# A change to a kernel

A Trainium2 kernel in raw Bass. Each change is traced through the code before it is run; then its result is given, and at the end why.

## The inputs

From the reference program:

~~~python
kernel_name = 'mk_adaln_ffn_d2_seqx_r4_0d8ace'
~~~

The reference program's inputs, by name, type and shape:

~~~text
x: float32 [128, 64, 1024]
itok_B_0_15: int32 [128]
itok_B_6_15: int32 [128]
L0_cond_weights: float32 [16, 64, 64]
L0_ffn_W_base: float32 [1024, 1024]
L0_ffn_b_base: float32 [1024]
L0_ffn_W_router: float32 [8, 1024]
L0_ffn_A: float32 [8, 16, 1024]
L0_ffn_B: float32 [8, 1024, 16]
L1_cond_base_weight: float32 [1024, 1024]
L1_cond_base_bias: float32 [1024]
L1_cond_lora_A_w: float32 [32, 16, 1024]
L1_cond_lora_B_w: float32 [32, 1024, 16]
L1_ffn_weight: float32 [1024, 1024]
L1_ffn_bias: float32 [1024]
L1_ffn_input_scale: float32 [1]
L1_ffn_weight_scale: float32 [1]
~~~

## The kernel

This version passes the check below. Parts that the changes do not touch are left out, as marked.

~~~python
from contextlib import ExitStack
from itertools import zip_longest
import numpy as np
import concourse.bass as bass
from concourse import mybir
F32 = mybir.dt.float32
F32R = mybir.dt.float32r
BF16 = mybir.dt.bfloat16
U32 = mybir.dt.uint32
I32 = mybir.dt.int32
ALU = mybir.AluOpType
ACT = mybir.ActivationFunctionType
AXIS = mybir.AxisListType
P = 128
BATCH, CH, D = 128, 64, 1024
TILES = BATCH * CH // P
PER_TILE = P // CH
KC = D // P
HALF = 512
EXPERTS, RANK = 8, 16
ER = EXPERTS * RANK
LORA_SCALE = 2.0
LORAS = 32
LR = PER_TILE * RANK
G0_START = (0, 392, 776)
G0_WIDTH = (392, 384, 384)
G0_OUT = (ER + EXPERTS, 0, 0)
G0_COL = (0, 256, 640)
W0_COLS = ER + EXPERTS + D
G1_BASE = (320, 352, 352)
G1_COL = (0, 320, 672)
G1_AT = tuple(LR + c for c in G1_COL)
W1_COLS = LR + D
STACK = 3 * LR + 2
ROUND_C = 1.5 * 2.0 ** 20
MIN_NORMAL = 2.0 ** -6
OVERFLOW_C = float(np.float32(2.0 ** 127 / 235.0))
PREP_TILES = 18
WQ_TILES = range(2, 18)
WQ_A_TILE = 2
WQ_COLS = 256
WQ_PIECES = D * D // P // WQ_COLS
WQ_STEPS = 7
POOL_PIECES_A_TILE = 3
def wq_pieces(t):
    first = WQ_A_TILE * (t - WQ_TILES[0])
    return range(first, min(first + WQ_A_TILE, WQ_PIECES)) if t in WQ_TILES else ()
def build(nc, x, ids0, ids1, wc, m0, b0, b_base, w1t, base_bias, a1, b1, wf, bias2, s_in, s_w, out):
    x_t = x.rearrange("b c t -> (b c) t").rearrange("(n p) t -> n p t", p=P)
    out_t = out.rearrange("b c t -> (b c) t").rearrange("(n p) t -> n p t", p=P)
    x1_dram = nc.dram_tensor("x1_scratch", (TILES, P, D), F32, kind="Internal").ap()
    x1t_dram = nc.dram_tensor("x1t_scratch", (TILES, P, D), F32, kind="Internal").ap()
    a1_dram = nc.dram_tensor("a1_split", (LORAS, P, 2 * KC * RANK), F32, kind="Internal").ap()
    b1_dram = nc.dram_tensor("b1_split", (LORAS * RANK, 2, D), F32, kind="Internal").ap()
    b1_ids = b1_dram.rearrange("(i r) s n -> i r s n", r=RANK)
    with ExitStack() as whole:
        def sb(name, shape, dt, stack=whole):
            return stack.enter_context(nc.sbuf_tensor(name, shape, dt))
        def sem(name):
            return whole.enter_context(nc.semaphore(name))
        bank_g = whole.enter_context(nc.psum_tensor("bank_g", [P, 3, 512], F32))
        bank_t = whole.enter_context(nc.psum_tensor("bank_t", [P, 2, 512], F32))
        bank_f = whole.enter_context(nc.psum_tensor("bank_f", [P, 2, 512], F32))
# ... lines 64 to 70 left out
        ids1_sb = sb("ids1_sb", [1, BATCH], I32)
        s_in_sb = sb("s_in_sb", [P, 1], F32)
        s_w_sb = sb("s_w_sb", [P, 1], F32)
        inv_in = sb("inv_in", [P, 1], F32)
        inv_w = sb("inv_w", [P, 1], F32)
        s_out = sb("s_out", [P, 1], F32)
# ... lines 77 to 84 left out
        s_const = sem("s_const")
        mask_set = sem("mask_set")
        ones_set = sem("ones_set")
        s_scale = sem("s_scale")
        with ExitStack() as p1:
# ... lines 90 to 92 left out
            b0l = sb("b0l", [P, D], F32R, p1)
            x1_blocks = sb("x1_blocks", [P, D], F32, p1)
            wbd = sb("wbd", [P, 2, P], F32, p1)
            b_base_sb = sb("b_base_sb", [P, D], F32, p1)
            hw = sb("hw", [P, ER], F32, p1)
            hw_parts = sb("hw_parts", [P, 2, ER], F32, p1)
            hwt = sb("hwt", [P, 2, P], F32R, p1)
            wq_val = sb("wq_val", [P, 2, WQ_COLS], F32, p1)
            wq_pow = sb("wq_pow", [P, WQ_COLS], F32, p1)
            wq_nan = wq_pow[:, :].bitcast(BF16)[:, 0:WQ_COLS]
            negmax = sb("negmax", [P, 1], F32, p1)
            esum = sb("esum", [P, 1], F32, p1)
            rsum = sb("rsum", [P, 1], F32, p1)
            top_sum = sb("top_sum", [P, 1], F32, p1)
            top_inv = sb("top_inv", [P, 1], F32, p1)
            expo = sb("expo", [P, EXPERTS], F32, p1)
            probs = sb("probs", [P, 2 * EXPERTS], F32, p1)
            sorted8 = sb("sorted8", [P, 8], F32, p1)
            to_replace = sb("to_replace", [P, 8], F32, p1)
            without_top = sb("without_top", [P, 2 * EXPERTS], F32, p1)
            top_probs = sb("top_probs", [P, EXPERTS], F32, p1)
            wq_raw = wq[:, :, :].rearrange("p k n -> p (k n)").bitcast(F32).rearrange("p (q n) -> p q n", n=HALF)
            stage = [wq_raw[:, q, :] for q in range(KC)]
            stage += [x1buf[:, q // 2, (q % 2) * HALF:(q % 2 + 1) * HALF] for q in range(4)]
            slots = len(stage)
            x_loaded = [sem(f"x_loaded{b}") for b in range(2)]
            wc_loaded = [sem(f"wc_loaded{b}") for b in range(2)]
            stage_loaded = [sem(f"stage_loaded{q}") for q in range(slots)]
            w0_hi = sem("w0_hi")
            w0_lo = sem("w0_lo")
            b_base_loaded = sem("b_base_loaded")
            wbd_zeroed = sem("wbd_zeroed")
            st_ps = [sem(f"st_ps{h}") for h in range(2)]
            hi_done = [sem(f"hi_done{h}") for h in range(2)]
            lo_done = [sem(f"lo_done{h}") for h in range(2)]
            h_ps = sem("h_ps")
            negmax_done = sem("negmax_done")
            exp_done = sem("exp_done")
            rsum_done = sem("rsum_done")
            probs_done = sem("probs_done")
# ... lines 133 to 140 left out
            hw_hi_done = sem("hw_hi_done")
            hw_lo_done = sem("hw_lo_done")
            hwt_done = [sem(f"hwt_done{e}") for e in range(2)]
            acc_ps = [sem(f"acc_ps{g}") for g in range(3)]
            xb_done = sem("xb_done")
            x1_done = [sem(f"x1_done{g}") for g in range(3)]
            blocks_done = sem("blocks_done")
            blocks_stored = sem("blocks_stored")
            x1_stored = [sem(f"x1_stored{b}") for b in range(2)]
            pool_loaded = [sem(f"pool_loaded{b}") for b in range(2)]
            pool_hi = sem("pool_hi")
            pool_lo = sem("pool_lo")
            split_stored = sem("split_stored")
            wq_loaded = [sem(f"wq_loaded{b}") for b in range(2)]
            wq_step = sem("wq_step")
            w0_units = [("w", g, k) for g in range(2) for k in range(KC)]
            w0_units += [("b", h, 0) for h in range(2)]
            w0_units += [("w", 2, k) for k in range(KC)]
            w0_need = (KC, 2 * KC, len(w0_units))
            def w0_places(unit):
                kind, g, k = unit
                if kind == "b":
                    cols = slice(g * HALF, (g + 1) * HALF)
                    return b0[:, cols], HALF, b0h[:, cols], b0l[:, cols]
                cols = slice(G0_START[g], G0_START[g] + G0_WIDTH[g])
                return m0[k * P:(k + 1) * P, cols], G0_WIDTH[g], w0h[:, k, cols], w0l[:, k, cols]
            pool_units = [("A", u, 0) for u in range(LORAS // 4)]
            pool_units += [("B", r, h) for r in range(LORAS * RANK // P) for h in range(2)]
            tables = len(pool_units)
            pool_units += [("W", k, g) for k in range(KC) for g in range(3)]
            def pool_places(n):
                kind, u, v = pool_units[n]
                if kind == "A":
                    src = a1[4 * u:4 * u + 4].rearrange("i p c -> p i c")
                    to = [a1_dram[4 * u:4 * u + 4, :, s * P:(s + 1) * P].rearrange("i p c -> p i c") for s in range(2)]
                elif kind == "B":
                    src = b1[u * P:(u + 1) * P, v * HALF:(v + 1) * HALF]
                    to = [b1_dram[u * P:(u + 1) * P, s, v * HALF:(v + 1) * HALF] for s in range(2)]
                else:
                    cols = slice(G1_AT[v], G1_AT[v] + G1_BASE[v])
                    src = w1t[u * P:(u + 1) * P, G1_COL[v]:G1_COL[v] + G1_BASE[v]]
                    return src, G1_BASE[v], w1h_k[:, u, cols], w1l_k[:, u, cols], None
                cols = slice(n * HALF, (n + 1) * HALF)
                return src, HALF, w1h[:, cols], w1l[:, cols], to
            def pool_pieces(t):
                return range(POOL_PIECES_A_TILE * t, min(POOL_PIECES_A_TILE * (t + 1), len(pool_units)))
            def wq_place(u):
                per = D // WQ_COLS
                return u // per, slice(u % per * WQ_COLS, (u % per + 1) * WQ_COLS)
        with ExitStack() as p2:
# ... lines 191 to 236 left out
            def turned(operand, h):
                return operand[:, h * HALF:(h + 1) * HALF].rearrange("p (k a j) -> p k a j", k=KC // 2, a=4)
            def in_blocks(tile, h):
                ordered = tile.rearrange("p (a k j) -> p k a j", a=4, k=KC)
                return ordered[:, h * KC // 2:(h + 1) * KC // 2]
            moves = [[(a, q) for a in part for q in range(4)] for part in ((0,), (1, 2, 3))]
            def move_hw(engine_move, share):
                for a, q in moves[share]:
                    last = engine_move(hwt[32 * q:32 * q + 32, :, 32 * a:32 * a + 32],
                                       hw_parts[32 * a:32 * a + 32, :, 32 * q:32 * q + 32])
                last.then_inc(hwt_done[share], 1)
            def move_h(engine_move, share):
                for a in sorted({a for a, _ in moves[share]}):
                    for s, part in enumerate((0, 1, 0)):
                        last = engine_move(ht[LR * s:LR * (s + 1), 32 * a:32 * a + 32],
                                           h_parts[32 * a:32 * a + 32, part, :])
                last.then_inc(ht_done[share], 1)
            last_parts = (range(0, G1_COL[2] // P), range(G1_COL[2] // P, KC))
            rqt_last = xbuf[:, 0, 0:D // 2].bitcast(BF16)
        with nc.Block() as block:
            @block.sync
            def _(sp):
# ... lines 259 to 262 left out
                def load_cond(t, b):
                    for j in range(PER_TILE):
                        which = sp.value_load(ids0_sb[0:1, bass.ds(PER_TILE * t + j, 1)], min_val=0, max_val=15)
                        rows = slice(j * CH, (j + 1) * CH)
                        sp.dma_start(wbd[rows, b, rows],
                                     wc[bass.ds(which, 1)].rearrange("a c d -> (a c) d")).then_inc(wc_loaded[b], 16)
                load_cond(0, 0)
                for n, unit in enumerate(w0_units):
                    src, width, _, _ = w0_places(unit)
                    if n >= slots:
                        sp.wait_ge(w0_lo, n - slots + 1)
                    sp.dma_start(stage[n % slots][:, 0:width], src).then_inc(stage_loaded[n % slots], 16)
                    if n == KC - 1:
                        sp.dma_start(b_base_sb[:, :], b_base.partition_broadcast(P)).then_inc(b_base_loaded, 16)
                        sp.dma_start(s_in_sb[:, :], s_in.partition_broadcast(P)).then_inc(s_const, 16)
                        sp.dma_start(s_w_sb[:, :], s_w.partition_broadcast(P)).then_inc(s_const, 16)
                        sp.dma_start(xbuf[:, 1, :], x_t[1]).then_inc(x_loaded[1], 16)
                        load_cond(1, 1)
                sp.dma_start(ids1_sb[:, :], ids1.rearrange("(a n) -> a n", a=1)).then_inc(s_ids, 16)
                def load_pool_piece(n):
                    src, width, _, _, _ = pool_places(n)
                    sp.dma_start(raw[:, n % 2, 0:width], src).then_inc(pool_loaded[n % 2], 16)
                def load_wq_piece(u):
                    k, cols = wq_place(u)
                    sp.dma_start(wq_val[:, u % 2, :], wf[k * P:(k + 1) * P, cols])\
                      .then_inc(wq_loaded[u % 2], 16)
                for n in range(2):
                    load_pool_piece(n)
                    load_wq_piece(n)
                def feed(t):
                    quantized = [*wq_pieces(t - 1)[WQ_A_TILE - 1:], *wq_pieces(t)[:WQ_A_TILE - 1]]
                    for n, u in zip_longest(pool_pieces(t), quantized):
                        feed_pool(n)
                        feed_wq(u)
                def feed_pool(n):
                    if n is not None:
                        sp.wait_ge(pool_lo, n + 1)
                        kind = pool_units[n][0]
                        _, _, hi, lo, to = pool_places(n)
                        if to:
                            for dram, part in zip(to, (hi.bitcast(F32), lo.bitcast(F32))):
                                if kind == "A":
                                    part = part.rearrange("p (i c) -> p i c", i=4)
                                sp.dma_start(dram, part).then_inc(split_stored, 16)
                        if n + 2 < len(pool_units):
                            load_pool_piece(n + 2)
                def feed_wq(u):
                    if u is not None and u + 2 < WQ_PIECES:
                        sp.wait_ge(wq_step, WQ_STEPS * (u + 1))
                        load_wq_piece(u + 2)
                def tile(t, b, more):
                    sp.wait_ge(x1_done[2], t + 1)
                    sp.dma_start(x1_dram[bass.ds(t, 1)].rearrange("a p n -> (a p) n"),
                                 x1buf[:, b, :]).then_inc(x1_stored[b], 16)
                    if more:
                        sp.dma_start(xbuf[:, b, :], x_t[bass.ds(t + 2, 1)].rearrange("a p n -> (a p) n"))\
                          .then_inc(x_loaded[b], 16)
                        load_cond(t + 2, b)
                    sp.wait_ge(blocks_done, t + 1)
                    to = x1t_dram[bass.ds(t, 1)].rearrange("o (q i) (a m) -> a (o i) q m", i=32, a=4)
                    for a in range(4):
                        sp.dma_start(to[a], x1_blocks[32 * a:32 * a + 32, :].rearrange("i (q m) -> i q m", q=4))\
                          .then_inc(blocks_stored, 16)
# ... lines 326 to 331 left out
                def load_turned(t, b):
                    sp.dma_start(xbuf[:, b, :], x1t_dram[bass.ds(t, 1)].rearrange("a p n -> (a p) n"))\
                      .then_inc(turned_loaded[b], 16)
                def load_x1(t, b):
                    sp.dma_start(x1buf[:, b, :], x1_dram[bass.ds(t, 1)].rearrange("a p n -> (a p) n"))\
                      .then_inc(x1_loaded[b], 16)
                def adapter(row, j):
                    return sp.value_load(ids1_sb[0:1, bass.ds(PER_TILE * row + j, 1)], min_val=0, max_val=LORAS - 1)
                def load_a(which, b, j):
                    sp.dma_start(a_raw[:, b, j, :], a1_dram[bass.ds(which, 1)].rearrange("a p c -> (a p) c"))\
                      .then_inc(a_loaded[b], 16)
                def load_b(which, b, j):
                    for s, part in enumerate((0, 0, 1)):
                        row = s * LR + j * RANK
                        sp.dma_start(b_stack[b][row:row + RANK, :].bitcast(F32),
                                     b1_ids[bass.ds(which, 1), :, part, :].rearrange("a r n -> (a r) n"))\
                          .then_inc(b_loaded[b], 16)
                sp.wait_ge(s_ids, 32)
                sp.wait_ge(split_stored, 32 * tables)
                sp.wait_ge(pool_lo, len(pool_units))
                for t in range(2):
                    for j in range(PER_TILE):
# ... lines 354 to 365 left out
                sp.wait_ge(blocks_stored, 64 * TILES)
                sp.dma_start(bias2_sb[:, :], bias2.partition_broadcast(P)).then_inc(bias2_loaded, 16)
                load_x1(1, 1)
                sp.wait_ge(bias_split, 2)
# ... lines 370 to 373 left out
                def store_out(t, b):
                    sp.wait_ge(out_done[1], t + 1)
                    sp.dma_start(out_t[bass.ds(t, 1)].rearrange("a p n -> (a p) n"), obuf[:, b, :])\
                      .then_inc(out_stored[b], 16)
                def turn_rq(to, ks):
                    cols = slice(ks.start * P, ks.stop * P)
                    return sp.dma_start_transpose(to[:, cols].rearrange("p (k n) -> p k n", n=P), rq[:, cols])
                def tile(t, b, first, lag, more):
                    if more >= 1:
                        if not first:
                            sp.wait_ge(r_ps[2], t)
                            sp.wait_ge(slot_done, t)
                        for j in range(PER_TILE):
                            which = adapter(t + 1, j)
                            if not first:
                                load_a(which, 1 - b, j)
                            load_b(which, 1 - b, j)
                    if not first:
                        sp.wait_ge(s_const, 32)
                        sp.wait_ge(rq_done, t)
                        turn_rq(rqt, range(KC)).then_inc(rqt_in, 16)
                    if lag:
                        store_out(t - 2, b)
                    if more == 2:
                        sp.wait_ge(lo_done[1], TILES + t + 1)
                        sp.wait_ge(x1b_done, t + 1)
                        load_turned(t + 2, b)
                        load_x1(t + 2, b)
# ... lines 402 to 407 left out
                tile(TILES - 1, 1, False, True, 0)
                for n, ks in enumerate(last_parts):
                    sp.wait_ge(rq_done, TILES + n)
                    turn_rq(rqt_last, ks).then_inc(rqt_last_in[n], 16)
                store_out(TILES - 2, 0)
                store_out(TILES - 1, 1)
                for b in range(2):
                    sp.wait_ge(out_stored[b], 16 * TILES // 2)
            @block.gpsimd
            def _(pool):
                pool.memset(wbd[:, :, :], 0.0).then_inc(wbd_zeroed, 1)
                pool.memset(ones[:, :], 1.0).then_inc(ones_set, 1)
                pool.wait_ge(b_base_loaded, 16)
                def add_bias(t, b):
                    pool.wait_ge(st_ps[1], t + 1)
                    pool.tensor_tensor(xbuf[:, b, :], xbuf[:, b, :], b_base_sb[:, :], ALU.add).then_inc(xb_done, 1)
                def split(n):
                    _, width, hi, lo, _ = pool_places(n)
                    piece = raw[:, n % 2, 0:width]
                    pool.wait_ge(pool_loaded[n % 2], 16 * (n // 2 + 1))
                    if n == tables:
                        pool.wait_ge(split_stored, 32 * tables)
                    pool.tensor_scalar(hi, piece, 1.0, None, ALU.mult).then_inc(pool_hi, 1)
                    pool.wait_ge(pool_hi, n + 1)
                    pool.tensor_tensor(lo, piece, hi, ALU.subtract).then_inc(pool_lo, 1)
                for t in range(PREP_TILES):
                    add_bias(t, t % 2)
                    for n in pool_pieces(t):
                        split(n)
                with pool.Fori(PREP_TILES, TILES - 1, 2) as i:
                    add_bias(i, 0)
                    add_bias(i + 1, 1)
                one = ones[:, :].unsqueeze(2)
                def fill_slot(t, b, loads):
                    pool.wait_ge(a_loaded[b], 32 * loads)
                    if not (isinstance(t, int) and t == 0):
                        pool.wait_ge(h1_ps, t)
                    for s, w in enumerate((w1h_k, w1l_k)):
                        to = w[:, :, 0:LR].rearrange("p k (j r) -> p j k r", j=PER_TILE)
                        for j in range(PER_TILE):
                            part = a_raw[:, b, j, s * P:(s + 1) * P].rearrange("p (k r) -> p k r", r=RANK)
                            last = pool.tensor_tensor(to[:, j], part, one.to_broadcast([P, KC, RANK]), ALU.mult)
                    last.then_inc(slot_done, 1)
                pool.wait_ge(ones_set, 1)
                fill_slot(0, 0, 1)
                pool.wait_ge(x1_done[2], TILES)
                pool.wait_ge(bias2_loaded, 16)
                def tile(t, b, x1_loads, a_loads, stored):
                    if a_loads is not None:
                        fill_slot(t + 1, 1 - b, a_loads)
                    pool.wait_ge(x1_loaded[b], 16 * x1_loads)
                    if stored is not None:
                        pool.wait_ge(out_stored[b], stored)
                    pool.tensor_tensor(obuf[:, b, :], x1buf[:, b, :], bias2_sb[:, :], ALU.add).then_inc(x1b_done, 1)
                tile(0, 0, 1, 1, None)
                tile(1, 1, 1, 2, None)
                with pool.Fori(2, TILES - 3, 2) as i:
                    half = pool.snap(i // 2)
                    tile(i, 0, half + 1, half + 1, 8 * i)
                    tile(i + 1, 1, half + 1, half + 2, 8 * i)
                tile(TILES - 2, 0, TILES // 2, TILES // 2, 8 * (TILES - 2))
                tile(TILES - 1, 1, TILES // 2, None, 8 * (TILES - 2))
            @block.scalar
            def _(act):
                def copy(to, source):
                    return act.activation(to, source, ACT.Copy)
                def st_hi(t):
                    for h in range(2):
                        act.wait_ge(st_ps[h], t + 1)
                        act.activation(st_h[:, h * HALF:(h + 1) * HALF], bank_t[:, h, :], ACT.Copy)\
                           .then_inc(hi_done[h], 1)
                for n, unit in enumerate(w0_units):
                    _, width, hi, _ = w0_places(unit)
                    act.wait_ge(stage_loaded[n % slots], 16 * (n // slots + 1))
                    act.activation(hi, stage[n % slots][:, 0:width], ACT.Copy,
                                   scale=LORA_SCALE if unit[0] == "b" else 1.0).then_inc(w0_hi, 1)
                    if n == 1:
                        st_hi(0)
                def tile(t, more):
                    act.wait_ge(negmax_done, t + 1)
                    act.activation(expo[:, :], bank_g[:, 0, ER:ER + EXPERTS], ACT.Exp, bias=negmax[:, :],
                                   accum_out=esum[:, :]).then_inc(exp_done, 1)
                    act.wait_ge(hw_lo_done, t + 1)
                    move_hw(copy, 0)
                    if more:
                        st_hi(t + 1)
                tile(0, True)
                tile(1, True)
                with act.Fori(2, TILES - 3, 2) as i:
                    tile(i, True)
                    tile(i + 1, True)
                tile(TILES - 2, True)
                tile(TILES - 1, False)
                def turned_hi(t, b, loads):
                    act.wait_ge(turned_loaded[b], 16 * loads)
                    act.wait_ge(main_done, t + 1)
                    for h in range(2):
                        act.activation(turned(st_h[:, :], h), in_blocks(xbuf[:, b, :], h), ACT.Copy)\
                           .then_inc(hi_done[h], 1)
                turned_hi(0, 0, 1)
                act.wait_ge(x1_done[2], TILES)
                act.wait_ge(bias_loaded, 16)
                act.activation(bias_h[:, :], bias_raw[:, :], ACT.Copy).then_inc(bias_split, 1)
                def tile(t, b, lag, loads):
                    act.wait_ge(h_lo_done, t + 1)
                    move_h(copy, 0)
                    if loads is not None:
                        turned_hi(t + 1, 1 - b, loads)
                    if lag:
                        act.wait_ge(rounded_done, t)
                    for g in range(3):
                        act.wait_ge(r_ps[g], t + 1)
                        at = LR if g == 0 else 0
                        act.activation(val[:, G1_COL[g]:G1_COL[g] + G1_BASE[g]],
                                       bank_g[:, g, at:at + G1_BASE[g]], ACT.Copy, scale=inv_in[:, :])\
                           .then_inc(val_done[g], 1)
                tile(0, 0, False, 1)
                tile(1, 1, True, 2)
                with act.Fori(2, TILES - 3, 2) as i:
                    half = act.snap(i // 2)
                    tile(i, 0, True, half + 1)
                    tile(i + 1, 1, True, half + 2)
# ... lines 530 to 532 left out
            def _(dve):
                dve.memset(probs[:, :], -1.0).then_inc(probs_done, 1)
                dve.memset(to_replace[:, :], -1.0).then_inc(replace_done, 1)
                dve.memset(slot_mask[:, :], 0.0).then_inc(mask_set, 1)
                dve.wait_ge(mask_set, 1)
                for j in range(PER_TILE):
                    dve.memset(slot_mask[j * CH:(j + 1) * CH, j * RANK:(j + 1) * RANK], 1.0).then_inc(mask_set, 1)
                def st_lo(t, h):
                    half = slice(h * HALF, (h + 1) * HALF)
                    dve.wait_ge(hi_done[h], t + 1)
                    dve.tensor_tensor(st_l[:, half], bank_t[:, h, :], st_h[:, half], ALU.subtract)\
                       .then_inc(lo_done[h], 1)
                for n, unit in enumerate(w0_units):
                    _, width, hi, lo = w0_places(unit)
                    dve.wait_ge(w0_hi, n + 1)
                    piece = stage[n % slots][:, 0:width]
                    if unit[0] == "b":
                        dve.scalar_tensor_tensor(lo, piece, LORA_SCALE, hi, ALU.mult, ALU.subtract).then_inc(w0_lo, 1)
                    else:
                        dve.tensor_tensor(lo, piece, hi, ALU.subtract).then_inc(w0_lo, 1)
                    if n == 1:
                        st_lo(0, 0)
                        st_lo(0, 1)
                dve.wait_ge(s_const, 32)
                dve.reciprocal(inv_in[:, :], s_in_sb[:, :]).then_inc(s_scale, 1)
                dve.reciprocal(inv_w[:, :], s_w_sb[:, :]).then_inc(s_scale, 1)
                dve.tensor_tensor(s_out[:, :], s_in_sb[:, :], s_w_sb[:, :], ALU.mult).then_inc(s_scale, 1)
                dve.wait_ge(s_scale, 3)
                def quantize_weight(u):
                    val = wq_val[:, u % 2, :]
                    power = wq_pow[:, :]
                    k, cols = wq_place(u)
                    to = wq[:, k, cols]
                    base = WQ_STEPS * u
                    dve.wait_ge(wq_loaded[u % 2], 16 * (u // 2 + 1))
                    dve.tensor_scalar(val, val, inv_w[:, :], None, ALU.mult).then_inc(wq_step, 1)
                    dve.wait_ge(wq_step, base + 1)
                    dve.tensor_scalar(power.bitcast(U32), val.bitcast(U32), 0x7F800000, None, ALU.bitwise_and)\
                       .then_inc(wq_step, 1)
                    dve.wait_ge(wq_step, base + 2)
                    dve.tensor_scalar(power, power, MIN_NORMAL, ROUND_C, ALU.max, ALU.mult).then_inc(wq_step, 1)
                    dve.wait_ge(wq_step, base + 3)
                    dve.tensor_tensor(val, val, power, ALU.add).then_inc(wq_step, 1)
                    dve.wait_ge(wq_step, base + 4)
                    dve.tensor_tensor(to, val, power, ALU.subtract).then_inc(wq_step, 1)
                    dve.wait_ge(wq_step, base + 5)
                    dve.tensor_scalar(wq_nan, to, OVERFLOW_C, 0.0, ALU.mult, ALU.mult).then_inc(wq_step, 1)
                    dve.wait_ge(wq_step, base + 6)
                    dve.tensor_tensor(to, to, wq_nan, ALU.add).then_inc(wq_step, 1)
                def tile(t, b, stored, blocks, more, wq_units=()):
                    n = t + 1
                    dve.wait_ge(h_ps, n)
                    dve.tensor_reduce(negmax[:, :], bank_g[:, 0, ER:ER + EXPERTS], AXIS.X, ALU.max, negate=True)\
                       .then_inc(negmax_done, 1)
                    dve.wait_ge(exp_done, n)
                    dve.reciprocal(rsum[:, :], esum[:, :]).then_inc(rsum_done, 1)
                    dve.max(sorted8[:, :], expo[:, :]).then_inc(sorted_done, 1)
                    dve.wait_ge(rsum_done, n)
                    dve.tensor_scalar(probs[:, 0:EXPERTS], expo[:, :], rsum[:, :], None, ALU.mult)\
                       .then_inc(probs_done, 1)
                    dve.wait_ge(sorted_done, n)
                    dve.tensor_scalar(to_replace[:, 0:2], sorted8[:, 0:2], rsum[:, :], None, ALU.mult)\
                       .then_inc(replace_done, 1)
                    dve.wait_ge(probs_done, n + 1)
# ... lines 597 to 601 left out
                    dve.wait_ge(top_sum_done, n)
                    dve.reciprocal(top_inv[:, :], top_sum[:, :]).then_inc(top_inv_done, 1)
                    dve.wait_ge(without_done, n)
                    dve.tensor_tensor(top_probs[:, :], probs[:, 0:EXPERTS], without_top[:, 0:EXPERTS],
                                      ALU.subtract).then_inc(top_done, 1)
                    dve.wait_ge(top_done, n)
                    dve.wait_ge(top_inv_done, n)
                    gate = top_probs[:, :].unsqueeze(2).to_broadcast([P, EXPERTS, RANK])
                    dve.scalar_tensor_tensor(hw[:, :].rearrange("p (e r) -> p e r", r=RANK),
                                             bank_g[:, 0, 0:ER].rearrange("p (e r) -> p e r", r=RANK),
                                             top_inv[:, :], gate, ALU.mult, ALU.mult).then_inc(hw_done, 1)
                    hi, lo = hw_parts[:, 0, :], hw_parts[:, 1, :]
                    dve.wait_ge(hw_done, n)
                    dve.transpose(lo, hw[:, :]).then_inc(hw_turned, 1)
                    dve.wait_ge(hw_turned, n)
                    dve.tensor_copy(hi.bitcast(F32R), lo).then_inc(hw_hi_done, 1)
                    dve.wait_ge(hw_hi_done, n)
                    dve.tensor_tensor(lo, lo, hi, ALU.subtract).then_inc(hw_lo_done, 1)
                    dve.wait_ge(hw_lo_done, n)
                    move_hw(dve.tensor_copy, 1)
                    for u in wq_units[0:1]:
                        quantize_weight(u)
                    for u in wq_units[1:WQ_A_TILE - 1]:
                        quantize_weight(u)
                    if more:
                        st_lo(n, 0)
                    dve.wait_ge(xb_done, n)
                    if stored is not None:
                        dve.wait_ge(x1_stored[b], stored)
                    for g in range(3):
                        dve.wait_ge(acc_ps[g], n)
                        width = G0_WIDTH[g] - G0_OUT[g]
                        cols = slice(G0_COL[g], G0_COL[g] + width)
                        dve.tensor_tensor(x1buf[:, b, cols], bank_g[:, g, G0_OUT[g]:G0_WIDTH[g]],
                                          xbuf[:, b, cols], ALU.add).then_inc(x1_done[g], 1)
                        if g == 0 and more:
                            st_lo(n, 1)
                    dve.wait_ge(x1_done[2], n)
                    if blocks is not None:
                        dve.wait_ge(blocks_stored, blocks)
                    dve.transpose(x1_blocks[:, :].rearrange("p (q k j) -> p k q j", q=4, k=KC),
                                  x1buf[:, b, :].rearrange("p (k q j) -> p k q j", q=4, k=KC)).then_inc(blocks_done, 1)
                    for u in wq_units[WQ_A_TILE - 1:]:
                        quantize_weight(u)
                for t in range(PREP_TILES):
                    tile(t, t % 2, 16 * (t // 2) if t >= 2 else None, 64 * t if t else None, True, wq_pieces(t))
                with dve.Fori(PREP_TILES, TILES - 3, 2) as i:
                    tile(i, 0, 8 * i, 64 * i, True)
                    tile(i + 1, 1, 8 * i, 64 * (i + 1), True)
                tile(TILES - 2, 0, 8 * (TILES - 2), 64 * (TILES - 2), True)
                tile(TILES - 1, 1, 8 * (TILES - 2), 64 * (TILES - 1), False)
                def quantize(n, tiles, turned, freed, cols=slice(0, D), g=2):
                    v, w = val[:, cols], power[:, cols]
                    dve.wait_ge(val_done[g], tiles)
                    dve.tensor_scalar(w.bitcast(U32), v.bitcast(U32), 0x7F800000, None,
                                      ALU.bitwise_and).then_inc(power_done, 1)
                    dve.wait_ge(power_done, n)
                    dve.tensor_scalar(w, w, MIN_NORMAL, ROUND_C, ALU.max, ALU.mult).then_inc(scaled_done, 1)
                    dve.wait_ge(scaled_done, n)
                    dve.tensor_tensor(v, v, w, ALU.add).then_inc(shifted_done, 1)
                    dve.wait_ge(shifted_done, n)
                    dve.tensor_tensor(rounded[:, cols], v, w, ALU.subtract).then_inc(rounded_done, 1)
                    dve.wait_ge(rounded_done, n)
                    dve.tensor_scalar(nan_or_0[:, cols], rounded[:, cols], OVERFLOW_C, 0.0, ALU.mult, ALU.mult)\
                       .then_inc(nan_done, 1)
                    dve.wait_ge(nan_done, n)
                    if turned is not None:
                        dve.wait_ge(rqt_in, 16 * turned)
                    if freed is not None:
                        dve.wait_ge(f_ps[1], freed)
                    dve.tensor_tensor(rq[:, cols], rounded[:, cols], nan_or_0[:, cols], ALU.add)\
                       .then_inc(rq_done, 1)
                def turned_lo(t, b):
                    for h in range(2):
                        dve.wait_ge(hi_done[h], TILES + t + 1)
                        last = dve.tensor_tensor(turned(st_l[:, :], h), in_blocks(xbuf[:, b, :], h),
                                                 turned(st_h[:, :], h), ALU.subtract)
                        last.then_inc(lo_done[h], 1)
                def finish(t, b, bank=bank_f):
                    dve.wait_ge(x1b_done, t + 1)
                    for h in range(2):
                        half = slice(h * HALF, (h + 1) * HALF)
                        dve.wait_ge(f_ps[h], t + 1)
                        dve.scalar_tensor_tensor(obuf[:, b, half], bank[:, h, :], s_out[:, :],
                                                 obuf[:, b, half], ALU.mult, ALU.add).then_inc(out_done[h], 1)
                def stack_h(t):
                    n = t + 1
# ... lines 689 to 699 left out
                    move_h(dve.tensor_copy, 1)
                def tile(t, b, lag, more):
                    if lag >= 1:
                        quantize(t, t, *((t - 1, t - 1) if lag >= 2 else (None, None)))
                    stack_h(t)
                    if lag >= 2:
                        finish(t - 2, b)
                    if more:
                        turned_lo(t + 1, 1 - b)
# ... lines 709 to 719 left out
                tile(TILES - 1, 1, 2, False)
                for n, ks in enumerate(last_parts):
                    quantize(TILES + n, TILES, TILES - 1, None, slice(ks.start * P, ks.stop * P), n + 1)
                finish(TILES - 2, 0)
                finish(TILES - 1, 1, bank_t)
            @block.tensor
            def _(pe):
                def cond(t, b, loads):
                    pe.wait_ge(x_loaded[b], 16 * loads)
                    pe.wait_ge(wc_loaded[b], 32 * loads)
                    for k in range(KC):
                        cols = slice((k % 4) * P, (k % 4 + 1) * P)
                        last = pe.matmul(bank_t[:, k // 4, cols], xbuf[:, b, k * P:(k + 1) * P], wbd[:, b, :],
                                         start=True, stop=True)
                        if k % 4 == 3:
                            last.then_inc(st_ps[k // 4], 1)
                def bank(g, n, split=True):
                    cols = slice(G0_START[g], G0_START[g] + G0_WIDTH[g])
                    to = bank_g[:, g, 0:G0_WIDTH[g]]
                    for k in range(KC):
                        if g == 0 and k == KC // 2:
                            pe.wait_ge(lo_done[1], n)
                        if not split:
                            pe.wait_ge(w0_lo, w0_need[g] - KC + k + 1)
                        rows = slice(k * P, (k + 1) * P)
                        pe.matmul(to, st_h[:, rows], w0h[:, k, cols], start=(k == 0), stop=False)
                        pe.matmul(to, st_h[:, rows], w0l[:, k, cols], start=False, stop=False)
                        last = pe.matmul(to, st_l[:, rows], w0h[:, k, cols], start=False, stop=(k == KC - 1))
                    return last
                def tile(t, b, loads, prior, more):
                    n = t + 1
                    pe.wait_ge(lo_done[0], n)
                    for g in range(3):
                        if prior:
                            pe.wait_ge(x1_done[g], t)
                        last = bank(g, n, prior)
                        if g == 0:
                            last.then_inc(h_ps, 1)
                        if g == 2 and not more:
                            last.then_inc(main_done, 1)
                    if more:
                        cond(n, 1 - b, loads)
                    for e in range(2):
                        pe.wait_ge(hwt_done[e], n)
                    for g in range(3):
                        to = bank_g[:, g, G0_OUT[g]:G0_WIDTH[g]]
                        cols = slice(G0_COL[g], G0_COL[g] + G0_WIDTH[g] - G0_OUT[g])
                        pe.matmul(to, hwt[:, 0, :], b0h[:, cols], start=False, stop=False, skip_group_check=True)
                        pe.matmul(to, hwt[:, 0, :], b0l[:, cols], start=False, stop=False, skip_group_check=True)
                        pe.matmul(to, hwt[:, 1, :], b0h[:, cols], start=False, stop=True, skip_group_check=True)\
                          .then_inc(acc_ps[g], 1)
                cond(0, 0, 1)
                tile(0, 0, 1, False, True)
                tile(1, 1, 2, True, True)
                with pe.Fori(2, TILES - 3, 2) as i:
                    half = pe.snap(i // 2)
                    tile(i, 0, half + 1, True, True)
                    tile(i + 1, 1, half + 2, True, True)
                tile(TILES - 2, 0, TILES // 2, True, True)
                tile(TILES - 1, 1, None, True, False)
                def bank(g, n):
                    cols = slice(G1_AT[g] - (LR if g == 0 else 0), G1_AT[g] + G1_BASE[g])
                    to = bank_g[:, g, 0:cols.stop - cols.start]
                    for k in range(KC):
                        if g == 0 and k == KC // 2:
                            pe.wait_ge(lo_done[1], TILES + n)
                        rows = slice(k * P, (k + 1) * P)
                        pe.matmul(to, st_h[:, rows], w1h_k[:, k, cols], start=(k == 0), stop=False)
                        pe.matmul(to, st_h[:, rows], w1l_k[:, k, cols], start=False, stop=False)
                        last = pe.matmul(to, st_l[:, rows], w1h_k[:, k, cols], start=False, stop=(k == KC - 1))
                    return last
                def ffn(t):
                    pe.wait_ge(rqt_in, 16 * (t + 1))
                    for h in range(2):
                        for k in range(KC):
                            last = pe.matmul(bank_f[:, h, :], rqt[:, k * P:(k + 1) * P],
                                             wq[:, k, h * HALF:(h + 1) * HALF], start=(k == 0), stop=(k == KC - 1))
                        last.then_inc(f_ps[h], 1)
                def last_ffn():
                    for n, ks in enumerate(last_parts):
                        pe.wait_ge(rqt_last_in[n], 16)
                        for h in range(2):
                            for k in ks:
                                last = pe.matmul(bank_t[:, h, :], rqt_last[:, k * P:(k + 1) * P],
                                                 wq[:, k, h * HALF:(h + 1) * HALF],
                                                 start=(k == 0), stop=(k == KC - 1))
                            if n == 1:
                                last.then_inc(f_ps[h], 1)
                def main(t, g, lag):
                    if lag:
                        pe.wait_ge(val_done[g], t)
                    else:
                        pe.wait_ge(x1_done[g], TILES)
                    last = bank(g, t + 1)
                    if g == 0:
                        last.then_inc(h1_ps, 1)
                    if g == 2:
                        last.then_inc(main_done, 1)
                def stacks_in(t, b, loads):
                    pe.wait_ge(b_loaded[b], 96 * loads)
                    for e in range(2):
                        pe.wait_ge(ht_done[e], t + 1)
                def add_lora(g, b):
                    at = LR if g == 0 else 0
                    pe.matmul(bank_g[:, g, at:at + G1_BASE[g]], ht[:, :],
                              b_stack[b][:, G1_COL[g]:G1_COL[g] + G1_BASE[g]],
                              start=False, stop=True, skip_group_check=True).then_inc(r_ps[g], 1)
                def operands_in(t):
                    pe.wait_ge(lo_done[0], TILES + t + 1)
                    pe.wait_ge(slot_done, t + 1)
                def tile(t, b, loads, lag):
                    operands_in(t)
                    for g in range(3):
                        main(t, g, lag)
                    if not lag:
                        pe.wait_ge(bias_rows, 64)
                        pe.wait_ge(ht_ones, 1)
                    stacks_in(t, b, loads)
                    for g in range(3):
                        add_lora(g, b)
                    if lag == 2:
                        pe.wait_ge(out_done[1], t - 1)
                    if lag:
                        ffn(t - 1)
# ... lines 844 to 861 left out
def kernel(x, itok_B_0_15, itok_B_6_15, L0_cond_weights, L0_ffn_W_base, L0_ffn_b_base, L0_ffn_W_router,
# ... lines 863 to 866 left out
    def lay(a):
        return np.ascontiguousarray(a)
# ... lines 869 to 888 left out
    args = {n: nc.dram_tensor(n, a.shape, mybir.dt.from_np(a.dtype), kind="ExternalInput").ap()
            for n, a in arrays.items()}
    out = nc.dram_tensor("out", (BATCH, CH, D), F32, kind="ExternalOutput").ap()
# ... lines 892 to 895 left out
~~~

## The check

Each version is built for the chip and then run in the instruction-level simulator with its race detector on. The run must end, and the outputs must be finite and agree with the reference within bounds. A version can fail by a data race, a semaphore race, a deadlock, NaN or inf, wrong values, a read of memory that it has not written, or a refusal by the build. The simulator fills memory that was never written with NaN and refuses most reads of bytes that still belong to an earlier tile.

## Change 1, to the kernel above

~~~diff
--- before.py
+++ after.py
@@ -42,6 +42,7 @@
 WQ_PIECES = D * D // P // WQ_COLS
 WQ_STEPS = 7
 POOL_PIECES_A_TILE = 3
+WARM_MATMULS = 20
 def wq_pieces(t):
     first = WQ_A_TILE * (t - WQ_TILES[0])
     return range(first, min(first + WQ_A_TILE, WQ_PIECES)) if t in WQ_TILES else ()
@@ -118,6 +119,7 @@
             x_loaded = [sem(f"x_loaded{b}") for b in range(2)]
             wc_loaded = [sem(f"wc_loaded{b}") for b in range(2)]
             stage_loaded = [sem(f"stage_loaded{q}") for q in range(slots)]
+            warm_zeroed = sem("warm_zeroed")
             w0_hi = sem("w0_hi")
             w0_lo = sem("w0_lo")
             b_base_loaded = sem("b_base_loaded")
@@ -153,10 +155,8 @@
             split_stored = sem("split_stored")
             wq_loaded = [sem(f"wq_loaded{b}") for b in range(2)]
             wq_step = sem("wq_step")
-            w0_units = [("w", g, k) for g in range(2) for k in range(KC)]
+            w0_units = [("w", g, k) for g in range(3) for k in range(KC)]
             w0_units += [("b", h, 0) for h in range(2)]
-            w0_units += [("w", 2, k) for k in range(KC)]
-            w0_need = (KC, 2 * KC, len(w0_units))
             def w0_places(unit):
                 kind, g, k = unit
                 if kind == "b":
@@ -272,12 +272,12 @@
                     if n >= slots:
                         sp.wait_ge(w0_lo, n - slots + 1)
                     sp.dma_start(stage[n % slots][:, 0:width], src).then_inc(stage_loaded[n % slots], 16)
-                    if n == KC - 1:
-                        sp.dma_start(b_base_sb[:, :], b_base.partition_broadcast(P)).then_inc(b_base_loaded, 16)
-                        sp.dma_start(s_in_sb[:, :], s_in.partition_broadcast(P)).then_inc(s_const, 16)
-                        sp.dma_start(s_w_sb[:, :], s_w.partition_broadcast(P)).then_inc(s_const, 16)
+                    if n == 3 * KC - 3:
                         sp.dma_start(xbuf[:, 1, :], x_t[1]).then_inc(x_loaded[1], 16)
                         load_cond(1, 1)
+                sp.dma_start(b_base_sb[:, :], b_base.partition_broadcast(P)).then_inc(b_base_loaded, 16)
+                sp.dma_start(s_in_sb[:, :], s_in.partition_broadcast(P)).then_inc(s_const, 16)
+                sp.dma_start(s_w_sb[:, :], s_w.partition_broadcast(P)).then_inc(s_const, 16)
                 sp.dma_start(ids1_sb[:, :], ids1.rearrange("(a n) -> a n", a=1)).then_inc(s_ids, 16)
                 def load_pool_piece(n):
                     src, width, _, _, _ = pool_places(n)
@@ -417,6 +417,7 @@
             def _(pool):
                 pool.memset(wbd[:, :, :], 0.0).then_inc(wbd_zeroed, 1)
                 pool.memset(ones[:, :], 1.0).then_inc(ones_set, 1)
+                pool.memset(x1_blocks[:, 0:P], 0.0).then_inc(warm_zeroed, 1)
                 pool.wait_ge(b_base_loaded, 16)
                 def add_bias(t, b):
                     pool.wait_ge(st_ps[1], t + 1)
@@ -476,6 +477,13 @@
                         act.wait_ge(st_ps[h], t + 1)
                         act.activation(st_h[:, h * HALF:(h + 1) * HALF], bank_t[:, h, :], ACT.Copy)\
                            .then_inc(hi_done[h], 1)
+                def exponent(t):
+                    act.wait_ge(negmax_done, t + 1)
+                    act.activation(expo[:, :], bank_g[:, 0, ER:ER + EXPERTS], ACT.Exp, bias=negmax[:, :],
+                                   accum_out=esum[:, :]).then_inc(exp_done, 1)
+                def first_block(t):
+                    act.wait_ge(hw_lo_done, t + 1)
+                    move_hw(copy, 0)
                 for n, unit in enumerate(w0_units):
                     _, width, hi, _ = w0_places(unit)
                     act.wait_ge(stage_loaded[n % slots], 16 * (n // slots + 1))
@@ -483,15 +491,16 @@
                                    scale=LORA_SCALE if unit[0] == "b" else 1.0).then_inc(w0_hi, 1)
                     if n == 1:
                         st_hi(0)
+                    if n == 2 * KC:
+                        exponent(0)
+                    if n == 2 * KC + 4:
+                        first_block(0)
                 def tile(t, more):
-                    act.wait_ge(negmax_done, t + 1)
-                    act.activation(expo[:, :], bank_g[:, 0, ER:ER + EXPERTS], ACT.Exp, bias=negmax[:, :],
-                                   accum_out=esum[:, :]).then_inc(exp_done, 1)
-                    act.wait_ge(hw_lo_done, t + 1)
-                    move_hw(copy, 0)
+                    exponent(t)
+                    first_block(t)
                     if more:
                         st_hi(t + 1)
-                tile(0, True)
+                st_hi(1)
                 tile(1, True)
                 with act.Fori(2, TILES - 3, 2) as i:
                     tile(i, True)
@@ -542,7 +551,8 @@
                     dve.wait_ge(hi_done[h], t + 1)
                     dve.tensor_tensor(st_l[:, half], bank_t[:, h, :], st_h[:, half], ALU.subtract)\
                        .then_inc(lo_done[h], 1)
-                for n, unit in enumerate(w0_units):
+                def split_w0(n):
+                    unit = w0_units[n]
                     _, width, hi, lo = w0_places(unit)
                     dve.wait_ge(w0_hi, n + 1)
                     piece = stage[n % slots][:, 0:width]
@@ -550,14 +560,12 @@
                         dve.scalar_tensor_tensor(lo, piece, LORA_SCALE, hi, ALU.mult, ALU.subtract).then_inc(w0_lo, 1)
                     else:
                         dve.tensor_tensor(lo, piece, hi, ALU.subtract).then_inc(w0_lo, 1)
-                    if n == 1:
-                        st_lo(0, 0)
-                        st_lo(0, 1)
-                dve.wait_ge(s_const, 32)
-                dve.reciprocal(inv_in[:, :], s_in_sb[:, :]).then_inc(s_scale, 1)
-                dve.reciprocal(inv_w[:, :], s_w_sb[:, :]).then_inc(s_scale, 1)
-                dve.tensor_tensor(s_out[:, :], s_in_sb[:, :], s_w_sb[:, :], ALU.mult).then_inc(s_scale, 1)
-                dve.wait_ge(s_scale, 3)
+                def scales():
+                    dve.wait_ge(s_const, 32)
+                    dve.reciprocal(inv_in[:, :], s_in_sb[:, :]).then_inc(s_scale, 1)
+                    dve.reciprocal(inv_w[:, :], s_w_sb[:, :]).then_inc(s_scale, 1)
+                    dve.tensor_tensor(s_out[:, :], s_in_sb[:, :], s_w_sb[:, :], ALU.mult).then_inc(s_scale, 1)
+                    dve.wait_ge(s_scale, 3)
                 def quantize_weight(u):
                     val = wq_val[:, u % 2, :]
                     power = wq_pow[:, :]
@@ -579,7 +587,7 @@
                     dve.tensor_scalar(wq_nan, to, OVERFLOW_C, 0.0, ALU.mult, ALU.mult).then_inc(wq_step, 1)
                     dve.wait_ge(wq_step, base + 6)
                     dve.tensor_tensor(to, to, wq_nan, ALU.add).then_inc(wq_step, 1)
-                def tile(t, b, stored, blocks, more, wq_units=()):
+                def route(t):
                     n = t + 1
                     dve.wait_ge(h_ps, n)
                     dve.tensor_reduce(negmax[:, :], bank_g[:, 0, ER:ER + EXPERTS], AXIS.X, ALU.max, negate=True)\
@@ -617,8 +625,12 @@
                     dve.tensor_copy(hi.bitcast(F32R), lo).then_inc(hw_hi_done, 1)
                     dve.wait_ge(hw_hi_done, n)
                     dve.tensor_tensor(lo, lo, hi, ALU.subtract).then_inc(hw_lo_done, 1)
-                    dve.wait_ge(hw_lo_done, n)
-                    move_hw(dve.tensor_copy, 1)
+                def tile(t, b, stored, blocks, more, wq_units=()):
+                    n = t + 1
+                    if not (isinstance(t, int) and t == 0):
+                        route(t)
+                        dve.wait_ge(hw_lo_done, n)
+                        move_hw(dve.tensor_copy, 1)
                     for u in wq_units[0:1]:
                         quantize_weight(u)
                     for u in wq_units[1:WQ_A_TILE - 1]:
@@ -643,7 +655,22 @@
                                   x1buf[:, b, :].rearrange("p (k q j) -> p k q j", q=4, k=KC)).then_inc(blocks_done, 1)
                     for u in wq_units[WQ_A_TILE - 1:]:
                         quantize_weight(u)
+                split_w0(0)
+                split_w0(1)
+                st_lo(0, 0)
+                st_lo(0, 1)
+                for n in range(2, 2 * KC):
+                    split_w0(n)
+                route(0)
+                for n in range(2 * KC, 3 * KC):
+                    split_w0(n)
+                dve.wait_ge(hw_lo_done, 1)
+                move_hw(dve.tensor_copy, 1)
+                for n in range(3 * KC, len(w0_units)):
+                    split_w0(n)
                 for t in range(PREP_TILES):
+                    if t == WQ_TILES[0]:
+                        scales()
                     tile(t, t % 2, 16 * (t // 2) if t >= 2 else None, 64 * t if t else None, True, wq_pieces(t))
                 with dve.Fori(PREP_TILES, TILES - 3, 2) as i:
                     tile(i, 0, 8 * i, 64 * i, True)
@@ -740,7 +767,7 @@
                         if g == 0 and k == KC // 2:
                             pe.wait_ge(lo_done[1], n)
                         if not split:
-                            pe.wait_ge(w0_lo, w0_need[g] - KC + k + 1)
+                            pe.wait_ge(w0_lo, g * KC + k + 1)
                         rows = slice(k * P, (k + 1) * P)
                         pe.matmul(to, st_h[:, rows], w0h[:, k, cols], start=(k == 0), stop=False)
                         pe.matmul(to, st_h[:, rows], w0l[:, k, cols], start=False, stop=False)
@@ -761,6 +788,8 @@
                         cond(n, 1 - b, loads)
                     for e in range(2):
                         pe.wait_ge(hwt_done[e], n)
+                    if not prior:
+                        pe.wait_ge(w0_lo, len(w0_units))
                     for g in range(3):
                         to = bank_g[:, g, G0_OUT[g]:G0_WIDTH[g]]
                         cols = slice(G0_COL[g], G0_COL[g] + G0_WIDTH[g] - G0_OUT[g])
@@ -768,6 +797,10 @@
                         pe.matmul(to, hwt[:, 0, :], b0l[:, cols], start=False, stop=False, skip_group_check=True)
                         pe.matmul(to, hwt[:, 1, :], b0h[:, cols], start=False, stop=True, skip_group_check=True)\
                           .then_inc(acc_ps[g], 1)
+                pe.wait_ge(warm_zeroed, 1)
+                zeros = x1_blocks[:, 0:P]
+                for _ in range(WARM_MATMULS):
+                    pe.matmul(bank_f[:, 0, 0:P], zeros, zeros, start=True, stop=True)
                 cond(0, 0, 1)
                 tile(0, 0, 1, False, True)
                 tile(1, 1, 2, True, True)
~~~

### Trace

1. The hunks, in diff order.
   - `WARM_MATMULS = 20`; semaphore `warm_zeroed`.
   - `w0_units` becomes 24 "w" units (g = 0, 1, 2), then two "b" units; `w0_need` goes.
   - SP: `xbuf[:, 1, :]` and `load_cond(1, 1)` move from n = 7 to n = 21; `b_base`, `s_in` and `s_w` move behind the loop.
   - Pool: a memset of `x1_blocks[:, 0:P]`.
   - ACT: `exponent(0)` after unit 16, `first_block(0)` after unit 20, `st_hi(1)` after the loop, `tile(0, True)` gone.
   - DVE: `split_w0`, `scales` and `route` become functions; `route(0)` sits between units 15 and 16, `move_hw` between 23 and 24, `scales()` before tile 2.
   - PE: `bank` waits `g * KC + k + 1`; a wait `w0_lo >= 26` precedes the first LoRA matmuls; 20 matmuls go into `bank_f[:, 0, 0:P]`.

2. Unit numbering. KC = 8, so g0 is units 0-7, g1 8-15, g2 16-23, b 24-25. PE waits for g = 0 run 1..8, for g = 1 9..16, for g = 2 17..24. Unit g*8+k is finished when `w0_lo` reaches g*8+k+1, because DVE splits in unit order. Each wait therefore covers both `w0h` (through `w0_hi`, which DVE waits on) and `w0l`. PE first reads `b0h` and `b0l` after `pe.wait_ge(w0_lo, len(w0_units))`, 26. The printed uses of `w0_need` are both edited away.

3. Stage slots. `slots` = 8 + 4 = 12. Unit 12 waits `w0_lo >= 1`, unit 21 waits 10, unit 25 waits 14. Slot 1 holds units 1, 13, 25; unit 13 is fully read at `w0_lo` 14, so its reuse is safe. ACT waits `16 * (n // slots + 1)`: 48 for unit 25, and three loads of slot 1 give 48. The next increment on a slot is issued only after the previous unit was split, so increments do not mix.

4. Can SP block on `route(0)`? Its largest loop wait is 14, and DVE splits 0..15 before `route(0)`. SP therefore gets through unit 25 and the three constant loads whatever route does. No cycle through SP.

5. The first tile across ACT, DVE and PE, as a possible cycle.
   - ACT does units 0, 1, `st_hi(0)`, then 2..16. DVE does 0, 1, both `st_lo`, then 2..15. PE's bank 0 needs `lo_done` 1 on both halves and `w0_lo` up to 8, so `h_ps` = 1 arrives.
   - DVE's `route(0)` raises `negmax_done`; ACT stands in `exponent(0)` after unit 16 and raises `exp_done`. Route finishes with `hw_lo_done` = 1, with no other ACT wait on its printed lines (lines 597-601 are left out).
   - ACT does 17..20 and then `first_block(0)`, which needs only `hw_lo_done` 1. DVE's units 16..20 need `w0_hi` 17..21, already given without that block; 21..23 come after it.
   - PE's bank 2 gets `w0_lo` 24. `cond(1, 1, 1)` needs `x_loaded[1]` 16 and `wc_loaded[1]` 32, both from SP at n = 21. DVE moves its share and splits 24 and 25 from ACT's units 24 and 25; neither waits for `st_hi(1)`. PE gets both `hwt_done` and 26.
   The chain ends without a cycle.

6. Then DVE `tile(0)`. It skips `route(0)`, since t is the int 0. `st_lo(1, 0)` needs `hi_done[0]` 2, from ACT's `st_hi(1)` after `st_ps` 2, from PE's cond. `xb_done` 1 needs Pool, which waits `b_base_loaded` 16, issued before the pool pieces. `acc_ps[0]` 1 follows step 5. All arrive.

7. Counts for later tiles. `route(0)` runs once, giving `h_ps`-gated increments of one each, and `probs_done` reaches 2 with its memset. ACT performs one `exponent`, one `first_block` and one `st_hi` for index 0, then `st_hi(1)`, then `tile(1)`. Tile 1 waits for 2 on each; a middle register tile i waits i+1; the last, 63, waits 64. Nothing is doubled or skipped. `hwt_done` gets one increment per share for tile 0.

8. Is `st_h` overwritten by `st_hi(1)` while tile 0 reads it? `st_ps` 2 is attached to matmuls issued after all three banks, and the Trainium skill's TensorE page says matmuls complete in program order. The same holds for `st_l` through `hi_done`. Ordered.

9. PSUM. While ACT reads `bank_g[:, 0]` for `exponent(0)`, PE may write `bank_g` 1. Each [P, 512] F32 slice is 2 KiB, one bank, so no bank is shared. DVE reads bank 0 for the max before `negmax_done` and the gated product after `exp_done`; ACT's only read lies between. PE returns to bank 0 after `hwt_done`. PE's `cond(1)` writes `bank_t` after `lo_done[0]` and `lo_done[1]` reached 1, so both readers are through.

10. Is `hw_parts` disturbed between `route(0)` and the late DVE `move_hw`? The units in between write only `w0l`. ACT reads block row a = 0 and DVE reads a = 1..3; `hwt` columns 0-31 and 32-127 are disjoint. The next write of `hw_parts` is in `route(1)`, behind `h_ps` 2, hence behind PE's wait on both `hwt_done`. Closed.

11. The warm matmuls. The operands are F32 SBUF, [128, 128], as in `cond`; the output is 128 F32 columns in one bank, legal for TensorE. Pool writes those bytes and PE waits `warm_zeroed` 1. Does the later DVE transpose into `x1_blocks` race them? It stands behind `x1_done[2]` 1, which follows `acc_ps[2]`, attached to a later PE matmul; program-order completion covers the reads, and PE's own wait carries the Pool write. Does the residue in `bank_f` matter? The result is zero, and `ffn` starts each half with `start=(k == 0)`, which overwrites all 512 columns. `finish` reads only after `f_ps`. The repeated writes are from one engine and accumulate nothing.

12. Moved constants. `scales()` waits `s_const` 32, both loads together, and runs before tile 2. `wq_pieces(0)` and `wq_pieces(1)` are empty, so the first `quantize_weight`, units 0 and 1 of tile 2, reads `inv_w` after `s_scale` 3. ACT reads `inv_in` in the second phase behind `x1_done[2] >= TILES`, which DVE's tiles reach after that wait. `s_out` is read by DVE far later. SP's `wait_ge(s_const, 32)` is met too.

13. Staging memory reuse. Slots 8-11 are in `x1buf`, last holding units 20-23. DVE's first `x1buf` write needs `acc_ps[0]`, hence `w0_lo` 26, so ACT and DVE reads are done. `wq` slots, last used by units 24, 25 and 14-19, are rewritten from tile 2. `xbuf[:, 1]` has no reader before `x_loaded[1]`. The new order keeps each of these reuses ordered.

14. Weighing. No new access lacks an order, no wait lacks its increments, and the arithmetic is the same with reordered preparation. The riskiest new access is PE's read of `x1_blocks` against DVE's later transpose, closed by `acc_ps` feeding `x1_done[2]`; the riskiest new wait is `exponent(0)` inside ACT's unit loop, closed because DVE needs only `w0_hi` 16 before `route(0)`. Lines 259-262 and 597-601 are not visible. The forecast is that the version passes.

Verdict before the run: it passes the check (chance of passing: 93 in 100).

### Result

The version passed the check.

## Why change 1 passed

A near version failed with a data race:

~~~text
RaceCondition: Serialization hazard (Pool instruction with Q7 core 0 reading SBUF partitions 32-47 then Pool instruction with Q7 core 2 reading SBUF partitions 32-47): the earlier instruction is Pool instruction #11 and engine Pool is only synchronized with Pool instructions through #7 when the current instruction issues; two Q7 cores both reading, or both writing, the same 16 SBUF partitions at the same time can corrupt data and hang the Pool engine (seen on trn2 hardware). Make the Pool engine wait for the earlier instruction's completion before it issues the current one.
Earlier instruction:
[cut]
~~~

From that version to this one:

~~~diff
--- before.py
+++ after.py
@@ -419,6 +419,4 @@
                 pool.memset(ones[:, :], 1.0).then_inc(ones_set, 1)
                 pool.memset(x1_blocks[:, 0:P], 0.0).then_inc(warm_zeroed, 1)
-                pool.wait_ge(hw_lo_done, 1)
-                move_hw(pool.tensor_copy, 1)
                 pool.wait_ge(b_base_loaded, 16)
                 def add_bias(t, b):
@@ -665,5 +663,9 @@
                     split_w0(n)
                 route(0)
-                for n in range(2 * KC, len(w0_units)):
+                for n in range(2 * KC, 3 * KC):
+                    split_w0(n)
+                dve.wait_ge(hw_lo_done, 1)
+                move_hw(dve.tensor_copy, 1)
+                for n in range(3 * KC, len(w0_units)):
                     split_w0(n)
                 for t in range(PREP_TILES):
~~~

In this version every printed Pool compute operand starts at partition 0 and spans all 128 partitions: the memsets, `add_bias`, `split`, `fill_slot` and the `obuf` add. So each Q7 core keeps to the same 16 partitions in every one of them.

The second share of the `hwt` copy is what could break this. `move_hw(..., 1)` covers a = 1, 2, 3 and q = 0..3, twelve copies on blocks such as `hw_parts[32 * a:32 * a + 32, ...]`. The near version ran them as `move_hw(pool.tensor_copy, 1)`. By the message, Pool instruction #11 has core 0 reading partitions 32-47 (cores are counted from the operand's start, 32 for a = 1). A later one has core 2 reading the same partitions, as a start-0 operand gives. That one is likely `add_bias`. Pool was synchronized only through #7.

The rule comes from the message. The Trainium skill's GPSIMD page adds that program order is no barrier between Q7 cores.

Here `move_hw(dve.tensor_copy, 1)` does the copies on DVE behind `dve.wait_ge(hw_lo_done, 1)`. ACT waits for none of them, DVE's `route(0)` needs only `w0_hi` 16 from ACT beforehand, and PE collects both `hwt_done` increments and `w0_lo` 26.

The trace in hindsight. Steps 5 and 10 decided it: the interleaved first tile ends without a cycle, and `hw_parts` and `hwt` stay intact until both shares are copied. Their counts hold on recount.

Step 2 is false in a detail: "The printed uses of `w0_need` are both edited away". There is one definition and one use, and both are gone.

No step examined which partitions each Q7 core touches in neighbouring Pool instructions. Step 11 considered the added Pool memset only against PE and DVE. It is a start-0, 128-partition operand and raises no such hazard.

Steps 5 and 7 rested partly on the left-out lines 597-601, as step 5 said. The pass settles that doubt for the simulator; a chip run is not run.

To carry over. When small partition-block copies are placed on or taken off Pool, compare each operand's start partition with its neighbours on Pool.
